# A change to a kernel

A Trainium2 kernel in raw Bass. Each change is traced through the code before it is run; then its result is given, and at the end why.

## The inputs

From the reference program:

~~~python
kernel_name = 'mk_gnn_resnorm_d2_gnn_r8_8e4340'
~~~

The reference program's inputs, by name, type and shape:

~~~text
x: float32 [6250, 256]
src: int32 [106250]
dst: int32 [106250]
edge_attr_256: float32 [106250, 256]
L0_gnn_W1: float32 [256, 256]
L0_gnn_b1: float32 [256]
L0_gnn_W2: float32 [256, 256]
L0_gnn_b2: float32 [256]
L0_gnn_bn1_gamma: float32 [256]
L0_gnn_bn1_beta: float32 [256]
L0_gnn_bn1_mean: float32 [256]
L0_gnn_bn1_var: float32 [256]
L0_gnn_bn2_gamma: float32 [256]
L0_gnn_bn2_beta: float32 [256]
L0_gnn_bn2_mean: float32 [256]
L0_gnn_bn2_var: float32 [256]
L1_gnn_W1m: float32 [256, 256]
L1_gnn_b1m: float32 [256]
L1_gnn_W2m: float32 [256, 256]
L1_gnn_b2m: float32 [256]
L1_gnn_W1u: float32 [256, 512]
L1_gnn_b1u: float32 [512]
L1_gnn_W2u: float32 [512, 256]
L1_gnn_b2u: float32 [256]
L1_gnn_gamma: float32 [256]
L1_gnn_beta: float32 [256]
~~~

## The kernel

This version passes the check below. Parts that the changes do not touch are left out, as marked.

~~~python
from collections import namedtuple
from contextlib import ExitStack
import numpy as np
import concourse.bass as bass
from concourse import mybir
ALU = mybir.AluOpType
ACT = mybir.ActivationFunctionType
AX_X = mybir.AxisListType.X
F32 = mybir.dt.float32
F32R = mybir.dt.float32r
I32 = mybir.dt.int32
P = 128
D = 256
KD = D // P
TILES = 8
PAIRS = TILES // 2
GROUP = TILES * P
WIN = 80
CHUNK = 242
BLK = 2
ROUND = 16
PER_ROUND = ROUND // PAIRS
ERING = 8
AHEAD = 3
ZBANKS = 4
EPS = 1e-5
OUTSIDE = -1.0e6
RSQRT_GUESS = 1597463007.0
VT = ["L0_b1", "L0_b2", "bn1_gamma", "bn1_beta", "bn1_mean", "bn1_var",
      "bn2_gamma", "bn2_beta", "bn2_mean", "bn2_var", "b2m", "b2u", "b1u_lo", "b1u_hi"]
VR = ["b1m", "gamma", "beta"]
A_AT, B_AT = 24, 30
STAGES_A = dict(xt=-10, xc=0, h=0, f=1, z1=2, d0=1, d1=2, d2=3, g=4, z2=5, t=7, u=8, uT=9, st=11, dev0=12, dev1=13,
                x1=14, x1T=15, xa=15, xb=16, x1Ts=17, xab=18, y0=18, y1=18, yr=20, y=22)
STAGES_B = dict(xa=0, xb=8, q=0, v0=3, g0=4, v1=7, g=8, w0=11, w1=12, r=13, dev0=16, dev1=17, t=20, s=21, ss=24,
# ... lines 36 to 38 left out
NO = -10 ** 6
LAST_A = dict(
    xc=(None, None, -10, -3, -3), h=(None, None, -10, -2, 1), f=(None, None, -10, -2, 1), z1=(None, None, -9, -2, 1),
    d0=(None, None, -9, NO, NO), d1=(None, None, -8, NO, NO), d2=(None, None, -7, NO, NO),
    g=(None, None, -8, -1, 2), z2=(None, None, -7, -1, 3), t=(None, None, -5, 0, 4), u=(None, None, -5, 0, 4),
    uT=(None, None, -5, 0, 5), st=(None, -14, -4, 2, 6), dev0=(None, -13, -4, NO, NO), dev1=(None, -12, -3, NO, NO),
    x1=(None, -12, -3, 3, 8), x1T=(None, -11, -2, 2, 7), x1Ts=(None, -10, -1, 3, 6), y0=(None, -9, 0, 6, 8),
    y1=(None, -9, 4, NO, NO), yr=(None, -8, 7, 9, 11), xa=(None, -10, 12, 13, 14), xb=(None, -9, 12, 13, 14),
    degrees=(NO, NO, NO, 15, 16), xab=(None, -6, 12, 13, 14), y=(None, -4, 7, 9, 11))
LAST_B = dict(
    xa=(None, None, -11, 0, 0), xb=(None, None, -11, 0, 0), q=(None, None, -10, -2, 1), v0=(None, -15, -6, 1, 5),
    g0=(None, -16, -8, -1, 3), v1=(None, -12, -4, 4, 5), g=(None, -14, -6, 2, 4), w0=(None, -10, -2, 6, 7),
    w1=(None, -9, -1, NO, NO), r=(None, -11, -3, 2, 4), dev0=(None, -10, NO, NO, NO), dev1=(None, -9, NO, NO, NO),
    t=(None, -8, -1, 2, 4), s=(None, -7, 0, 3, 6), ss=(-12, -6, 0, 3, 6), nb=(NO, 0, 2, NO, NO),
    o=(-8, 1, 5, NO, NO), rows=(NO, NO, NO, 5, 7), out=(-4, 4, 6, 7, 8))
# ... lines 54 to 60 stand in the diff
def rounds(eng, body, first, stop, last):
    for i in range(first):
        for s in range(ROUND):
            body(i, s)
    with eng.Fori(0, stop - first) as r:
        for s in range(ROUND):
            body(r + first, s)
    for n in range(stop * ROUND, last + 1):
        body(n // ROUND, n % ROUND)
def groups(eng, body, first, stop):
    for i in range(first):
        for q in range(PER_ROUND):
            body(i, q)
    with eng.Fori(0, stop - first) as r:
        for q in range(PER_ROUND):
            body(r + first, q)
def known(n):
    return isinstance(n, int)
def build(nc, x, xT, src, dst, edge, edgeT, w1T, w2T, w1m, w2mT, w1u, w2u, vt, vr, out):
    N = x.shape[0]
    E = edge.shape[0]
    full = E // GROUP
    G = -(-E // GROUP)
    M = G * PAIRS
    repeated = G * GROUP - E
    NW = -(-N // WIN)
    NPAD = N + WIN
    R = N // CHUNK
    ROUNDS = R + 1
    left = N - R * CHUNK
    C = R + 2
    H2 = w1u.shape[1]
    KH = H2 // P
    TURN = 512 - (KD + 1) * WIN
    assert M == ROUND * ROUNDS and G > full and KH == 2 * KD and G <= P and CHUNK % 2 == 0 and N % 4 == 2
    assert ENDING < left and left - ENDING <= P
    chunks = [(c * CHUNK, CHUNK) for c in range(R)] + [(R * CHUNK, left - ENDING), (N - ENDING, ENDING)]
# ... lines 98 to 101 left out
    def due(stage, at, stages, last, i, s):
        places = last.get(stage, (None,) * 5)
# ... lines 104 to 124 left out
    def nodes(c):
        n0, w = span(c)
        return slice(n0, n0 + w) if known(c) else bass.ds(n0, w)
# ... lines 128 to 135 left out
    with ExitStack() as ctx:
        def sb(name, shape, dt=F32):
            return ctx.enter_context(nc.sbuf_tensor(name, shape, dt))
        def sem(name):
            return ctx.enter_context(nc.semaphore(name))
        def sems(name, n):
            return [sem(f"{name}{i}") for i in range(n)]
        bank = [ctx.enter_context(nc.psum_tensor(f"bank{i}", [P, 512], F32)) for i in range(8)]
        acc = sb("acc", [P, KD + 1, NPAD])
        e_all = sb("e_all", [P, ERING, 2 * D])
# ... lines 146 to 148 left out
        m_all = sb("m_all", [P, ROUND, 2, D + 4])
        m_sb = [m_all[:, s, :, 0:D] for s in range(ROUND)]
        with ExitStack() as first:
            def sb_first(name, shape):
                return first.enter_context(nc.sbuf_tensor(name, shape, F32))
            ez_sb = [sb_first(f"ez{s}", [P, KD, AHEAD * P]) for s in range(2)]
            zc_sb = [sb_first(f"zc{s}", [P, AHEAD * D]) for s in range(2)]
            w1T_sb, w2T_sb = sb_first("w1T_sb", [P, KD, D]), sb_first("w2T_sb", [P, KD, D])
        m_hi, m_lo = ([sb(f"{n}{j}", [P, 2 * D], F32R) for j in range(ZBANKS)] for n in ("m_hi", "m_lo"))
        src_p, src_u = sb("src_p", [P, TILES, G], I32), sb("src_u", [P, TILES, G], I32)
        rel_p, rel_u = sb("rel_p", [P, TILES, G]), sb("rel_u", [P, TILES, G])
        src_0 = sb("src_0", [P, 2, TILES], I32)
        sel = [sb(f"sel{s}", [P, TILES, P], F32R) for s in range(2)]
        sum_n = [sb(f"sum_n{s}", [WIN, D + 1]) for s in range(2)]
        win_i = sb("win_i", [1, G], I32)
        win_bc = sb("win_bc", [P, G])
        iota_i = sb("iota_i", [P, WIN], I32)
        iota = sb("iota", [P, WIN])
        place = sb("place", [P, 1], I32)
        repeat, win_col = sb("repeat", [P, 1]), sb("win_col", [P, 1])
        extent = sb("extent", [P, 4])
        general = sb("general", [P, 1], I32)
        rel_k = sb("rel_k", [P, TILES])
        zero = sb("zero", [P, 1])
        eps, root = sb("eps", [P, 2 * BLK]), sb("root", [P, 2 * BLK])
        ones = sb("ones", [P, P])
        ident = sb("ident", [P, P])
        w1m_sb = sb("w1m_sb", [P, KD, D])
        w2u_sb = sb("w2u_sb", [P, KH, D])
        xt_x = w2u_sb[:, 0:KD, 0:left]
        wmu_sb = sb("wmu_sb", [P, KD, H2])
        bmu_hi, bmu_lo = (sb(n, [1, H2], F32R) for n in ("bmu_hi", "bmu_lo"))
        vt_sb = sb("vt_sb", [P, len(VT), KD])
        vr_sb = sb("vr_sb", [P, len(VR) + 1, D])
        bn_v, bn_r, bn_t2 = (sb(n, [P, 2 * KD]) for n in ("bn_v", "bn_r", "bn_t2"))
        bn_s, bn_c, bn_t = (sb(n, [P, 2, KD]) for n in ("bn_s", "bn_c", "bn_t"))
        st_n = sb("st_n", [P, BLK, 6])
        mv_n = sb("mv_n", [P, 2 * BLK, 2])
        ve_n, rs_n, nt_n = (sb(n, [P, 2 * BLK]) for n in ("ve_n", "rs_n", "nt_n"))
        nb_n = sb("nb_n", [P, BLK])
        small_n = Small(st_n, mv_n, ve_n, rs_n, nt_n, nb_n)
        some, some_x = sb("some", [1, CHUNK], F32R), sb("some_x", [1, left], F32R)
        small_x = [Small(sb(f"st_x{e}", [P, 1, 6]), sb(f"mv_x{e}", [P, 2, 2]), sb(f"ve_x{e}", [P, 2]),
                         sb(f"rs_x{e}", [P, 2]), sb(f"nt_x{e}", [P, 2]), sb(f"nb_x{e}", [P, 1])) for e in range(2)]
        node = sb("node", [P, 11, 2 * D])
        def by_feature(i, of=KD):
            half = node[:, i:i + of // KD, 0:KD * CHUNK]
            return half.rearrange("p a (k n) -> p a k n", n=CHUNK)
# ... lines 197 to 203 left out
        nodes_b = Tiles_b(q_n, g2_n, r_n, s_n, o_n, xa_l, xb_l, some)
        last_b = Tiles_b(q_n, g2_n, r_n, by_node(6), by_node(6), by_node(7), by_node(8), some)
# ... lines 206 to 209 left out
        def tiles_a(c):
# ... lines 211 to 213 left out
            n0 = chunks[c][0] - R * CHUNK
            h, xc, f, u = (message_slot(e, i) for i in range(4))
            x1, xa, xb = (m_all[:, i, e:e + 1, 0:D] for i in (12, 13, 14))
            return Tiles_a(xt_x[:, :, n0:n0 + chunks[c][1]], h, xc, f, f, u, x1, xc, message_rows(e, 4, 1), xa, xb)
        def degree_rows(c):
            n0 = chunks[c][0] - R * CHUNK
            return m_all[:, 15, :, n0:n0 + chunks[c][1]]
        def tiles_b(c):
# ... lines 222 to 224 left out
            n0 = chunks[c][0] - R * CHUNK
            g2 = m_all[:, 6 * e + 1:6 * e + 3, :, 0:chunks[c][1]]
            return Tiles_b(message_slot(e, 0), g2, message_rows(e, 3, 0), message_rows(e, 3, 1), message_rows(e, 4, 0),
                           message_rows(e, 4, 1), message_rows(e, 5, 0), some_x[:, n0:n0 + chunks[c][1]])
# ... lines 229 to 234 left out
        w1u_sb = node[:, 7:9, :]
# ... lines 236 to 238 left out
        def vec(name, k):
            return vt_sb[:, VT.index(name), k:k + 1]
        def row(name, rows, blocks):
            i = len(VR) if name == "b2u" else VR.index(name)
            return vr_sb[0:rows, i, :].unsqueeze(1).broadcast_to([rows, blocks, D])
        win_in, vt_in, w1m_in, consts_in = map(sem, ("win_in", "vt_in", "w1m_in", "consts_in"))
        src_first, ends_in = sem("src_first"), sems("ends_in", 2)
        consts_made = sem("consts_made")
        tiny = sem("tiny")
        win_ready, win_spread, extent_ready, counted, general_made = map(
            sem, ("win_ready", "win_spread", "extent_ready", "counted", "general_made"))
        ends_ready, lists_turned, lists_made = map(sem, ("ends_ready", "lists_turned", "lists_made"))
        bn_made, acc_zero, w_fused, w_kept = map(sem, ("bn_made", "acc_zero", "w_fused", "w_kept"))
        e_in, m_in = sems("e_in", ERING), sems("m_in", ROUND)
        ez_in, z_out = sems("ez_in", 2), sems("z_out", 2)
        z_ahead0, z_ahead, z_kept0, z_kept, z_put = map(sem, ("z_ahead0", "z_ahead", "z_kept0", "z_kept", "z_put"))
        e_moved = sem("e_moved")
        added, act_made, act_high, act_low, z_made = map(sem, ("added", "act_made", "act_high", "act_low", "z_made"))
        sel_made, pair_summed, sum_copied, sum_turned, acc_done = map(
            sem, ("sel_made", "pair_summed", "sum_copied", "sum_turned", "acc_done"))
        waited = sem("waited")
        gen_go, gen_added, gen_rel, gen_sel, gen_seg, gen_copied, gen_turned, gen_acc = map(
            sem, ("gen_go", "gen_added", "gen_rel", "gen_sel", "gen_seg", "gen_copied", "gen_turned", "gen_acc"))
        (xt_in, a_h, a_xc, a_f, a_z1, a_g, a_z2, a_t, a_u, a_uT, a_rs, a_x1, a_x1T, a_x1Ts, a_xab, a_y, a_yr, a_clear,
         a_dev, xab_out, y_out) = map(sem, (
            "xt_in", "a_h", "a_xc", "a_f", "a_z1", "a_g", "a_z2", "a_t", "a_u", "a_uT", "a_rs", "a_x1", "a_x1T",
            "a_x1Ts", "a_xab", "a_y", "a_yr", "a_clear", "a_dev", "xab_out", "y_out"))
        (xa_in, xb_in, b_q, b_v0, b_v, b_g0, b_g, b_w, b_r, b_s, b_nb, b_o, b_dev, o_out) = map(sem, (
            "xa_in", "xb_in", "b_q", "b_v0", "b_v", "b_g0", "b_g", "b_w", "b_r", "b_s", "b_nb", "b_o", "b_dev", "o_out"))
        xt_x_in, w2u_in = sem("xt_x_in"), sem("w2u_in")
        xa_x_in, xb_x_in, x_dev = sems("xa_x_in", 3), sems("xb_x_in", 3), sems("x_dev", 2)
        eps_added, rooted, x_x1, x_o = map(sem, ("eps_added", "rooted", "x_x1", "x_o"))
        def dev_a(c):
            return (x_dev[c - R], 0) if ending(c) else (a_dev, DEV_A * c)
        def dev_b(c):
            return (x_dev[c - R], 4) if ending(c) else (b_dev, DEV_B * c)
# ... lines 275 to 277 left out
        def edge_rows(n):
            g, j = divmod(n, PAIRS)
            rows = edge[first_edge(g):first_edge(g) + GROUP, :].rearrange("(p u) d -> p u d", u=TILES)
            return rows[:, 2 * j:2 * j + 2, :]
        def edge_columns(g, first, last):
            e0 = first_edge(g)
            return edgeT[:, e0 + first * P:e0 + last * P].rearrange("(k p) e -> p k e", p=P)
# ... lines 285 to 290 left out
        def z_bank(s):
            return bank[4 + s % ZBANKS]
        def e_bank(s):
            return bank[4 + s % 2]
        ahead_bank = bank[6:8]
        def node_bank(c, i):
            return bank[(4 + 2 * (c - R) if ending(c) else 2) + i]
        def v_bank(c, half):
            return bank[4 + 2 * (c - R) + half if ending(c) else 3]
# ... lines 300 to 313 left out
        def _(sp):
            sp.dma_start(src_0[:], src[0:2 * GROUP].rearrange("(g p u) -> p g u", p=P, u=TILES)).then_inc(src_first, 16)
            sp.dma_start(vt_sb[:], vt).then_inc(vt_in, 16)
            for n in range(ERING):
# ... lines 318 to 320 left out
                if n in (1, 5):
                    g = n // PAIRS
                    sp.dma_start(ez_sb[g][:], edge_columns(g, TILES - AHEAD, TILES)).then_inc(ez_in[g], 16)
# ... lines 324 to 338 left out
            def edges_first(n):
# ... lines 340 to 347 left out
                if j == 3 and 1 <= g <= G:
                    sp.wait_ge(z_kept0, g)
                    sp.wait_ge(z_kept, g)
# ... lines 351 to 359 left out
            def node_a(i, s):
                if (i, s) == (0, ROUND - 1):
                    sp.dma_start(xt_x, xT.rearrange("(k p) n -> p k n", p=P)[:, :, R * CHUNK:N]).then_inc(xt_x_in, 16)
# ... lines 363 to 369 left out
                for c in due_a("xab", i, s):
                    rows, t = rows_of(c)[0], tiles_a(c)
                    sp.wait_ge(a_xab, 2 * (c + 1))
                    sp.dma_start(node_rows(xa_dram, c), t.xa[0:rows, :, :]).then_inc(xab_out, 16)
                    sp.dma_start(node_rows(xb_dram, c), t.xb[0:rows, :, :]).then_inc(xab_out, 16)
# ... lines 375 to 377 left out
            def node_b(i, s):
                for c in due_b("xa", i, s):
# ... lines 380 to 388 left out
                    sp.dma_start(t.xa[0:rows, :, :], node_rows(xa_dram, c)).then_inc(loaded, 16)
                for c in due_b("xb", i, s):
# ... lines 391 to 394 left out
                    sp.dma_start(t.xb[0:rows, :, :], node_rows(xb_dram, c)).then_inc(loaded, 16)
# ... lines 396 to 434 left out
        def _(pool):
# ... lines 436 to 443 left out
            pool.iota(iota_i[:], pattern=[[1, WIN]], base=0, channel_multiplier=0).then_inc(consts_made, 1)
            pool.iota(place[:], pattern=[[1, 1]], base=0, channel_multiplier=1).then_inc(consts_made, 1)
# ... lines 446 to 478 left out
            rows = CHUNK // BLK
# ... lines 480 to 490 left out
        def _(act):
            whole = full // 16 * 16
            for i, array in enumerate((dst, src)):
                for g0, g1 in ((0, whole), (whole, full)):
                    act.dma_start(ends_i[i][g0:g1, :], array[g0 * GROUP:g1 * GROUP].rearrange("(g e) -> g e", e=GROUP)
# ... lines 496 to 503 left out
            act.copy(acc[:], zero[:].unsqueeze(2).broadcast_to([P, KD + 1, NPAD])).then_inc(acc_zero, 1)
# ... lines 505 to 507 left out
            def keep_weights():
                act.wait_ge(w_fused, 1)
                for k in range(KD):
                    act.copy(wmu_sb[:, k, :], bank[2 + k][:]).then_inc(w_kept, 1)
            def keep_bias():
                act.wait_ge(w_fused, 2)
                act.copy(bmu_hi[:], bank[2][0:1, :]).then_inc(w_kept, 1)
            def node_a(i, s):
                for c in due_a("xc", i, s):
                    w, t = span(c)[1], tiles_a(c)
                    if ending(c):
                        act.wait_ge(xt_x_in, 16)
                        act.wait_ge(pair_summed, M - PAIRS)
# ... lines 521 to 536 left out
                for c in due_a("g", i, s):
# ... lines 538 to 541 left out
                    for k in range(KD):
                        last = act.activation(t.g[:, k, 0:w], node_bank(c, 0)[:, k * CHUNK:k * CHUNK + w], ACT.Gelu,
                                              bias=vec("L0_b1", k))
                    last.then_inc(a_g, 1)
                for c in due_a("x1", i, s):
# ... lines 547 to 553 left out
                    for b in range(blocks):
                        last = act.activation(t.x1[0:rows, b, :], node_bank(c, 1)[0:rows, b * D:(b + 1) * D], ACT.Identity,
                                              bias=m.nb[0:rows, b:b + 1], scale=m.rs[0:rows, b:b + 1])
# ... lines 557 to 586 left out
            def move_edges(i, s):
# ... lines 588 to 590 left out
                act.copy(e_bank(s)[:], e_all[:, s % ERING, :]).then_inc(e_moved, 1)
# ... lines 592 to 594 left out
            def keep_two(i, q):
# ... lines 596 to 598 left out
                act.copy(zc_sb[q % 2][:, 0:2 * D], ahead_bank[0][:]).then_inc(z_kept0, 1)
            def keep_third(i, q):
                act.wait_ge(z_ahead, PER_ROUND * i + q + 1)
                act.copy(zc_sb[q % 2][:, 2 * D:3 * D], ahead_bank[1][:, 0:D]).then_inc(z_kept, 1)
            def put_z(i, s, taken):
# ... lines 604 to 609 left out
                act.copy(z_bank(s)[:, lo:2 * D], e_all[:, s % ERING, lo:2 * D]).then_inc(z_put, 1)
# ... lines 611 to 616 left out
            def copy_sums(first, i, q):
                h = PER_ROUND * i + q
                act.wait_ge(pair_summed, first + PAIRS * h + PAIRS)
                if not (known(h) and first == 0 and h < 2):
                    act.wait_ge(sum_turned, first // PAIRS + h - 1)
                act.copy(sum_n[q % 2][:], bank[q % 2][0:WIN, 0:D + 1]).then_inc(sum_copied, 1)
            def first_pass(i, s):
                if not known(i) or i * ROUND + s < M:
                    relu(i, s)
                after = (i, s + 2) if s + 2 < ROUND else (i + 1, s + 2 - ROUND)
# ... lines 627 to 634 left out
                before = (i, q - 1) if q else (i - 1, PER_ROUND - 1)
# ... lines 636 to 647 left out
            def second_pass(i, s):
# ... lines 649 to 655 left out
                before = (i, q - 2) if q >= 2 else (i - 1, q - 2 + PER_ROUND)
# ... lines 657 to 687 left out
        def _(pe):
            def turn_ends(i, by_place, to):
                rows = ends_f[i].rearrange("g (p u) -> g u p" if by_place else "g (u p) -> g u p", u=TILES)
                for u in range(TILES):
                    last = pe.transpose(bank[to + u // 4][:, u % 4 * G:(u % 4 + 1) * G], rows[:, u, :], ident[0:G, 0:G])
# ... lines 693 to 697 left out
            pe.matmul(bank[4][:, 0:1], ones[:], extent[:, 2:3], start=True, stop=True).then_inc(counted, 1)
# ... lines 699 to 706 left out
            def fuse_weights():
                pe.wait_ge(consts_in, 16 * 6)
                for i in range(KD):
                    for k in range(KD):
                        last = pe.matmul(bank[2 + i][:], w2mT_sb[:, k, i * P:(i + 1) * P], w1u_sb[:, k, :],
                                         start=(k == 0), stop=(k == KD - 1))
                last.then_inc(w_fused, 1)
            def fuse_bias():
                pe.wait_ge(vt_in, 16)
                pe.wait_ge(w_kept, KD)
                for k in range(KD):
                    pe.matmul(bank[2][0:1, :], vec("b2m", k), w1u_sb[:, k, :], start=(k == 0), stop=(k == KD - 1))
                pe.matmul(bank[3][:, 0:D], ones[0:1, :], b2u_row[:].rearrange("a k p -> a (k p)"), start=True, stop=True
                          ).then_inc(w_fused, 1)
            def dense(psum, weights, values, w):
                for i in range(KD):
                    for k in range(KD):
                        last = pe.matmul(psum[:, i * CHUNK:i * CHUNK + w], weights[:, k, i * P:(i + 1) * P],
                                         values[:, k, 0:w], start=(k == 0), stop=(k == KD - 1))
                return last
            def node_a(i, s):
                for c in due_a("z1", i, s):
# ... lines 729 to 736 left out
                    else:
                        pe.wait_ge(w_kept, KD + 3)
# ... lines 739 to 742 left out
                for c in due_a("uT", i, s):
                    rows, blocks = rows_of(c)
                    pe.wait_ge(a_u, c + 1)
                    if ending(c):
                        if c == R:
                            pe.wait_ge(added, M)
                        else:
                            pe.wait_ge(z_kept, G)
# ... lines 751 to 757 left out
                for c in due_a("x1T", i, s):
# ... lines 759 to 763 left out
                    for b in range(blocks):
                        for k in range(KD):
                            last = pe.transpose(node_bank(c, 1)[:, k * CHUNK + b * rows:k * CHUNK + (b + 1) * rows],
# ... lines 767 to 778 left out
            def node_b(i, s):
                for half, (stage, made) in enumerate((("v0", b_v0), ("v1", b_v))):
                    for c in due_b(stage, i, s):
# ... lines 782 to 787 left out
                                pe.wait_ge(b_r, c)
                        for f in range(KD):
                            psum = v_bank(c, half)[:, f * CHUNK:f * CHUNK + w]
                            m = slice((half * KD + f) * P, (half * KD + f + 1) * P)
                            for k in range(KD):
                                pe.matmul(psum, wmu_sb[:, k, m], t.q[:, k, 0:w], start=(k == 0), stop=False)
                            pe.matmul(psum, bmu_lo[:, m], t.some[:, 0:w], start=False, stop=False)
                            last = pe.matmul(psum, bmu_hi[:, m], t.some[:, 0:w], start=False, stop=True)
                        last.then_inc(made, 1)
                for b in range(BLK):
                    for c in due_b(("w0", "w1")[b], i, s):
                        rows, blocks = rows_of(c)
                        if b == 0:
                            pe.wait_ge(b_g, c + 1)
# ... lines 802 to 809 left out
            def turn_sums(psum, sums, degrees):
                for k in range(KD):
                    last = pe.matmul(psum[:, TURN + k * WIN:TURN + (k + 1) * WIN], sums[:, k * P:(k + 1) * P],
                                     ident[0:WIN, 0:WIN], start=True, stop=True, is_transpose=True, skip_group_check=True)
                if degrees:
                    last = pe.matmul(psum[:, TURN + KD * WIN:512], sums[:, D:D + 1].broadcast_to([WIN, P]),
                                     ident[0:WIN, 0:WIN], start=True, stop=True, skip_group_check=True)
                return last
            def tile_sums(psum, selection, slot, u):
                return pe.matmul(psum[:, 0:D + 1], selection[:, u, :].bitcast(F32), m_all[:, slot, u % 2, 0:D + 1],
                                 start=(u == 0), stop=(u == TILES - 1), skip_group_check=True)
            def sum_all_windows(h, q):
                pe.sem_inc(gen_go, 1)
                with pe.Fori(0, NW) as k:
                    n = h * NW + k
                    pe.wait_ge(gen_sel, n + 1)
                    pe.wait_ge(gen_acc, n + 1)
                    for u in range(TILES):
                        last = tile_sums(bank[0], sel[0], PAIRS * q + u // 2, u)
                    last.then_inc(gen_seg, 1)
                    pe.wait_ge(gen_copied, n + 1)
# ... lines 831 to 841 stand in the diff
                                     w1m_sb[:, k, :], start=(k == 0), stop=(k == KD - 1))
                if a:
                    last.then_inc(z_ahead if a == AHEAD - 1 else z_ahead0, 1)
            def sums(i, s):
# ... lines 846 to 848 left out
                if j == 0:
                    pe.wait_ge(sel_made, g + 1)
                    if not (known(g) and g < 2):
                        pe.wait_ge(acc_done, g - 1)
                for u in (2 * j, 2 * j + 1):
                    last = tile_sums(bank[q % 2], sel[q % 2], s, u)
                last.then_inc(pair_summed, 1)
            def turn_group(first, i, q):
                h = first + PER_ROUND * i + q
# ... lines 858 to 863 stand in the diff
                if not (known(i) and ROUND * i + s < ZBANKS):
                    pe.wait_ge(taken, ROUND * i + s - ZBANKS + 1)
# ... lines 866 to 870 left out
            def sums_split(i, s):
# ... lines 872 to 874 left out
                if j == 0:
                    pe.wait_ge(sel_made, h + 1)
# ... lines 877 to 880 left out
                for t in range(2):
                    u = 2 * j + t
                    for part in (m_lo, m_hi):
                        last = pe.matmul(bank[q % 2][:, 0:D], sel[q % 2][:, u, :], part[s % ZBANKS][:, t * D:(t + 1) * D],
                                         start=(u == 0 and part is m_lo), stop=(u == TILES - 1 and part is m_hi),
                                         skip_group_check=True)
                last.then_inc(pair_summed, 1)
            def first_pass(i, s):
                q, j = divmod(s, PAIRS)
# ... lines 890 to 898 stand in the diff
                    turn_group(0, *before)
                if known(i) and i * ROUND + s == M:
                    turn_group(0, *before)
# ... lines 902 to 907 left out
            def second_pass(i, s):
# ... lines 909 to 914 left out
                before = (i, 0) if q == 3 else (i - 1, q + 1)
                if j == 0 and (not known(i) or 0 <= PER_ROUND * before[0] + before[1] < G - LAST_SUMS):
                    turn_group(G, *before)
                if last_group(TURNS, i, s):
                    turn_group(G, *last_group(TURNS, i, s))
# ... lines 920 to 926 stand in the diff
                for j in range(3):
                    product(i, PAIRS * q + j, gen_added)
                pe.wait_ge(act_made, M + ROUND * i + PAIRS * (q + 1))
                sum_all_windows(G + PER_ROUND * i + q, q)
            def banks_left():
# ... lines 932 to 934 left out
                pe.wait_ge(z_kept, G)
            with pe.If(is_general > 0):
                pe.wait_ge(win_ready, 1)
                pe.matmul(bank[0][:, 0:G], ones[0:1, :], win_f[:], start=True, stop=True).then_inc(win_spread, 1)
# ... lines 939 to 950 left out
        def _(dve):
            steps = [0]
            def link(instruction):
                steps[0] += 1
                instruction.then_inc(tiny, 1)
                dve.wait_ge(tiny, steps[0])
# ... lines 957 to 969 left out
            dve.memset(zero[:], 0.0).then_inc(acc_zero, 1)
            for s in range(2):
                dve.memset(sel[s][:, :, WIN:P].bitcast(F32), 0.0)
            dve.memset(m_all[:, :, :, D:D + 1], 1.0)
            dve.memset(extent[:], 0.0)
            link(dve.memset(ones[:], 1.0))
            dve.sem_inc(gen_acc, 1)
            dve.memset(late[:, 0:need[0]], 0.0)
            for c in range(C - 1):
                if need[c] < need[c + 1]:
# ... lines 980 to 983 left out
            link(dve.tensor_copy(bn_t2[:, 0:KD], vt_sb[:, var_at[0], :]))
            link(dve.tensor_copy(bn_t2[:, KD:2 * KD], vt_sb[:, var_at[1], :]))
            for step in rsqrt_guess(bn_r[:], bn_v[:], bn_t2[:], bn_t2[:]):
                link(step)
            for _ in range(3):
                for step in newton(bn_r[:], bn_v[:], bn_t2[:]):
                    link(step)
            link(dve.tensor_tensor(bn_s[:, 0, :], bn_r[:, 0:KD], v["bn1_gamma"], ALU.mult))
            link(dve.tensor_tensor(bn_s[:, 1, :], bn_r[:, KD:2 * KD], v["bn2_gamma"], ALU.mult))
            link(dve.tensor_tensor(bn_t[:, 0, :], bn_s[:, 0, :], v["bn1_mean"], ALU.mult))
            link(dve.tensor_tensor(bn_c[:, 0, :], v["bn1_beta"], bn_t[:, 0, :], ALU.subtract))
            link(dve.tensor_tensor(bn_t[:, 1, :], v["L0_b2"], v["bn2_mean"], ALU.subtract))
            link(dve.tensor_tensor(bn_t[:, 1, :], bn_t[:, 1, :], bn_s[:, 1, :], ALU.mult))
# ... lines 997 to 999 left out
            dve.tensor_copy(iota[:], iota_i[:])
            link(dve.tensor_scalar(repeat[:], place[:], float(full), OUTSIDE, ALU.is_equal, ALU.mult))
            dve.wait_ge(ends_in[0], 48)
            link(dve.tensor_copy(ends_f[0], ends_i[0]))
            link(dve.tensor_copy(win_col[0:G, :], ends_f[0][:, 0:1]))
            link(dve.tensor_scalar(ends_f[0], ends_f[0], win_col[0:G, :], None, ALU.subtract))
            dve.tensor_reduce(extent[0:G, 0:1], ends_f[0], AX_X, ALU.min)
            link(dve.tensor_reduce(extent[0:G, 1:2], ends_f[0], AX_X, ALU.max))
# ... lines 1008 to 1013 left out
            link(dve.tensor_tensor(late[:], late[:], win_f[:], ALU.subtract))
            link(dve.tensor_reduce(late[:, 0:1], late[:], AX_X, ALU.max))
            link(dve.tensor_scalar(late[:, 0:1], late[:, 0:1], 0.0, None, ALU.is_gt))
            link(dve.tensor_scalar(extent[:, 3:4], extent[:, 1:2], float(WIN - 1), None, ALU.is_gt))
            link(dve.tensor_scalar(extent[:, 0:1], extent[:, 0:1], 0.0, None, ALU.is_lt))
            link(dve.tensor_tensor(extent[:, 2:3], extent[:, 0:1], extent[:, 3:4], ALU.max))
# ... lines 1020 to 1023 left out
            dve.tensor_scalar(general[:], bank[4][:, 0:1], 1.0, None, ALU.min).then_inc(general_made, 1)
            for i, (to, at) in enumerate(((rel_p, 0), (src_p, 2), (rel_u, 6), (src_u, 0))):
                dve.wait_ge(lists_turned, i + 1)
                for half in range(2):
                    last = dve.tensor_copy(to[:, 4 * half:4 * half + 4, :],
# ... lines 1029 to 1049 stand in the diff
                                  ALU.add).then_inc(done, 1)
            def accumulate_group(first, i, q, rows):
                h = first + PER_ROUND * i + q
                g = PER_ROUND * i + q
                w = dve.value_load(win_i[0:1, g:g + 1] if known(g) else win_i[0:1, bass.ds(g, 1)], min_val=0, max_val=N - 1)
                dve.wait_ge(sum_turned, h + 1)
                if not (known(h) and h < 1):
                    dve.wait_ge(acc_done, h)
                accumulate(bank[2 if first else q % 2], w, rows, acc_done)
            def all_windows(rel, first, i, q, rows):
                g = PER_ROUND * i + q
# ... lines 1061 to 1072 stand in the diff
                    dve.tensor_copy(sum_n[0][:], bank[0][0:WIN, 0:D + 1]).then_inc(gen_copied, 1)
                    dve.wait_ge(gen_turned, n + 1)
                    accumulate(bank[0], k * WIN, rows, gen_acc)
# ... lines 1076 to 1092 left out
            def low_part(i, s):
                dve.wait_ge(act_high, ROUND * i + s + 1)
                dve.wait_ge(act_made, M + ROUND * i + s + 1)
                dve.tensor_tensor(m_lo[s % ZBANKS][:], z_bank(s)[:], m_hi[s % ZBANKS][:].bitcast(F32), ALU.subtract
# ... lines 1097 to 1105 left out
            def deviation(m, rows, first, at):
                y, v, t = m.rs[0:rows, at], m.ve[0:rows, at], m.nt[0:rows, at]
                if first:
# ... lines 1109 to 1121 left out
            def node_a(i, s):
                for c in due_a("h", i, s):
# ... lines 1124 to 1132 left out
                    dve.scalar_tensor_tensor(out=t.h[:, :, 0:w], in0=t.xt[:, :, 0:w], scalar=2.0,
                                             in1=acc[:, 0:KD, nodes(c)], op0=ALU.mult, op1=ALU.add).then_inc(a_h, 1)
# ... lines 1135 to 1152 left out
                for c in due_a("u", i, s):
# ... lines 1154 to 1157 left out
                    for k in range(KD):
                        last = dve.scalar_tensor_tensor(out=t.u[:, k, 0:w], in0=t.h[:, k, 0:w], scalar=bn_s[:, 1, k:k + 1],
# ... lines 1160 to 1177 left out
                for c in due_a("x1", i, s):
                    if ending(c):
# ... lines 1180 to 1182 left out
                        dve.tensor_scalar(tiles_a(c).x1[0:rows, 0, :], node_bank(c, 1)[0:rows, 0:D], m.mv[0:rows, 0, 0:1],
                                          m.rs[0:rows, 0:1], ALU.subtract, ALU.mult).then_inc(x_x1, 1)
# ... lines 1185 to 1192 left out
                for stage, name in (("xa", "b2u"), ("xb", "beta")):
                    for c in due_a(stage, i, s):
# ... lines 1195 to 1201 left out
                        to = t.xa if name == "b2u" else t.xb
                        dve.tensor_tensor(to[0:rows, :, :], t.x1[0:rows, :, :], row(name, rows, blocks), ALU.add
                                          ).then_inc(a_xab, 1)
                for c in due_a("degrees", i, s):
                    degrees, (dev, n) = degree_rows(c), dev_a(c)
                    dve.wait_ge(pair_summed, M)
                    chain(dve.tensor_scalar(degrees[:, 0, :], acc[:, KD, nodes(c)], 1.0, None, ALU.max), dev, n + 3)
                    chain(dve.reciprocal(degrees[:, 1, :], degrees[:, 0, :]), dev, n + 4)
                    clear(c, degrees[:, 1, :])
            def node_b(i, s):
                for c in due_b("q", i, s):
                    w, t = span(c)[1], tiles_b(c)
                    if later(c):
                        dve.wait_ge(b_v, c)
                    dve.wait_ge(acc_done, G + groups_needed(c))
                    over_degree = acc[:, KD:KD + 1, nodes(c)]
                    dve.tensor_scalar(t.some[:, 0:w], acc[0:1, KD, nodes(c)], 0.0, None, ALU.is_gt)
                    dve.tensor_tensor(t.q[:, :, 0:w], acc[:, 0:KD, nodes(c)],
                                      over_degree.broadcast_to([P, KD, w]), ALU.mult).then_inc(b_q, 1)
                for c in due_b("nb", i, s):
                    rows, blocks = rows_of(c)
                    dve.wait_ge(rooted, 3 if c == R - 2 else 4)
                    if c == R - 1:
                        dve.wait_ge(b_o, c)
                    negative_mean(small(c), rows, slice(BLK, 2 * BLK)).then_inc(b_nb, 1)
                for c in due_b("r", i, s):
# ... lines 1228 to 1235 left out
                    dve.tensor_tensor(t.r[0:rows, :, :],
                                      w_bank(c)[0:rows, 0:blocks * D].rearrange("p (b d) -> p b d", d=D),
                                      t.xa[0:rows, :, :], ALU.add).then_inc(b_r, 1)
# ... lines 1239 to 1241 left out
                for stage, first in (("dev0", True), ("dev1", False)):
                    for c in due_b(stage, i, s):
                        (rows, blocks), (dev, n), m = rows_of(c), dev_b(c), small(c)
                        alone = known(c) and c == 0
                        for k, step in enumerate(deviation(m, rows, first, slice(0, blocks if alone else 2 * blocks))):
                            chain(step, dev, n + (3 if first else 9) + k)
                        if not first and not alone:
# ... lines 1249 to 1251 left out
                for c in due_b("t", i, s):
                    (rows, blocks), t, (dev, n) = rows_of(c), tiles_b(c), dev_b(c)
                    for b in range(blocks):
                        last = dve.scalar_tensor_tensor(out=t.r[0:rows, b, :], in0=t.r[0:rows, b, :],
                                                        scalar=small(c).mv[0:rows, b, 0:1],
                                                        in1=vr_sb[0:rows, VR.index("gamma"), :],
                                                        op0=ALU.subtract, op1=ALU.mult)
                    chain(last, dev, n + (3 if apart_b(c) else 15))
                for c in due_b("s", i, s):
# ... lines 1261 to 1268 left out
                    for b in range(blocks):
                        last = dve.scalar_tensor_tensor(out=t.s[0:rows, b, :], in0=t.r[0:rows, b, :],
# ... lines 1271 to 1281 left out
                for c in due_b("rows", i, s):
# ... lines 1283 to 1285 left out
                    dve.tensor_scalar(t.o[0:rows, 0, :], t.s[0:rows, 0, :], m.mv[0:rows, 1, 0:1], m.rs[0:rows, 1:2],
                                      ALU.subtract, ALU.mult).then_inc(x_o, 1)
# ... lines 1288 to 1291 left out
            def second_pass_general(i, q):
                for j in range(PAIRS):
                    add_rows(i, PAIRS * q + j, False, gen_added)
                all_windows(rel_u, G, i, q, KD)
                dve.sem_inc(added, PAIRS)
            def first_pass(i, s):
# ... lines 1298 to 1300 left out
                before = (i, q - 1) if q else (i - 1, PER_ROUND - 1)
                if j == 3 and (not known(i) or 0 <= PER_ROUND * before[0] + before[1] < G - PER_ROUND):
                    accumulate_group(0, *before, KD + 1)
                if known(i) and G - PER_ROUND <= PER_ROUND * before[0] + before[1] < G:
                    if j == (1 if PER_ROUND * before[0] + before[1] == G - 1 else 2):
                        accumulate_group(0, *before, KD + 1)
                after = (i, q + 1) if q + 1 < PER_ROUND else (i + 1, 0)
                if j == 2 and (not known(i) or PER_ROUND * after[0] + after[1] < G):
                    selection(rel_p, 0, *after)
# ... lines 1310 to 1312 left out
            def second_pass(i, s):
                q, j = divmod(s, PAIRS)
                if not known(i) or i * ROUND + s < M:
                    add_rows(i, s, True, added)
# ... lines 1317 to 1327 stand in the diff
            def node_tiles_left():
                dve.wait_ge(a_clear, C)
                dve.wait_ge(a_xc, C)
# ... lines 1331 to 1336 stand in the diff
                link(dve.tensor_copy(win_bc[:], bank[0][:, 0:G]))
                keep_rest()
                groups(dve, first_pass_general, 1, ROUNDS)
                rounds(dve, node_a, *LOOP_A, A_END)
                node_tiles_left()
                groups(dve, second_pass_general, 1, ROUNDS)
                rounds(dve, node_b, *LOOP_B, B_END)
            with dve.Else():
# ... lines 1345 to 1350 stand in the diff
    from concourse.bass_utils import run_bass_kernel_spmd
    a = {k: np.asarray(v) for k, v in inputs.items()}
    names = {"L0_b1": "L0_gnn_b1", "L0_b2": "L0_gnn_b2", "b2m": "L1_gnn_b2m", "b2u": "L1_gnn_b2u"}
# ... lines 1354 to 1371 left out
~~~

## The check

Each version is built for the chip and then run in the instruction-level simulator with its race detector on. The run must end, and the outputs must be finite and agree with the reference within bounds. A version can fail by a data race, a semaphore race, a deadlock, NaN or inf, wrong values, a read of memory that it has not written, or a refusal by the build. The simulator fills memory that was never written with NaN and refuses most reads of bytes that still belong to an earlier tile.

## Change 1, to the kernel above

~~~diff
--- before.py
+++ after.py
@@ -54,7 +54,7 @@
 LAST_SUMS = 7
 COPIES = (None, -16, -15, -11, -7, -3, 0)
 TURNS = (-16, -12, -10, -7, -3, 1, 4)
-ADDITIONS = (-16, -15, -13, -10, -6, -2, 1)
+ADDITIONS = (None, -15, -13, -10, -6, -2, 1)
 Tiles_a = namedtuple("Tiles_a", "xt h xc f g u x1 x1T y xa xb")
 Tiles_b = namedtuple("Tiles_b", "q g2 r s o xa xb some")
 Small = namedtuple("Small", "st mv ve rs nt nb")
@@ -831,11 +831,14 @@
                     turn_sums(bank[0], sum_n[0], True).then_inc(gen_turned, 1)
                 pe.wait_ge(gen_seg, (h + 1) * NW)
                 pe.sem_inc(pair_summed, PAIRS)
-            def ahead(i, q, a):
+            def ahead(i, q, a, fast):
                 if a == 0:
                     pe.wait_ge(ez_in[q % 2], ez_used(i, q))
                 if a != 1 and not (known(i) and PER_ROUND * i + q < 1):
                     pe.wait_ge(z_kept if a else z_kept0, PER_ROUND * i + q)
+                if fast and a == AHEAD - 1:
+                    g = PER_ROUND * i + q
+                    pe.wait_ge(sel_made, min(g + 2, G) if known(g) else g + 2)
                 for k in range(KD):
                     last = pe.matmul(ahead_bank[a // 2][:, a % 2 * D:(a % 2 + 1) * D],
                                      ez_sb[q % 2][:, k, a * P:(a + 1) * P],
@@ -858,6 +861,7 @@
                 pe.wait_ge(sum_copied, h + 1)
                 if first:
                     pe.wait_ge(acc_done, h)
+                    pe.wait_ge(sel_made, min(h + 3, 2 * G) if known(h) else h + 3)
                 turn_sums(bank[2 if first else q % 2], sum_n[q % 2], first == 0).then_inc(sum_turned, 1)
             def product(i, s, taken):
                 pe.wait_ge(e_in[s % ERING], e_used_again(i, s))
@@ -890,9 +894,9 @@
                 if not known(i) or i * ROUND + s < M:
                     if known(i) and PER_ROUND * i + q == G - 1:
                         if j < 3:
-                            ahead(i, q, (0, 2, 1)[j])
+                            ahead(i, q, (0, 2, 1)[j], True)
                     elif j != 1:
-                        ahead(i, q, max(j - 1, 0))
+                        ahead(i, q, max(j - 1, 0), True)
                     sums(i, s)
                 before = (i, q - 1) if q else (i - 1, PER_ROUND - 1)
                 if j == 1 and (not known(i) or 0 <= PER_ROUND * before[0] + before[1] < G - 1):
@@ -920,7 +924,7 @@
                 node_b(i, s)
             def sums_general(i, q):
                 for a in range(AHEAD):
-                    ahead(i, q, a)
+                    ahead(i, q, a, False)
                 pe.wait_ge(act_made, ROUND * i + PAIRS * (q + 1))
                 sum_all_windows(PER_ROUND * i + q, q)
             def products_general(i, q):
@@ -1029,21 +1033,27 @@
                                            bank[at + half][:, 0:4 * G].rearrange("p (u g) -> p u g", g=G))
                 last.then_inc(lists_made, 1)
             dve.wait_ge(lists_made, 4)
+            link(dve.tensor_copy(bank[7][:, D:D + WIN], iota[:]))
             dve.wait_ge(general_made, 1)
             is_general = dve.value_load(general[0:1, 0:1], min_val=0, max_val=1)
             def keep_rest():
                 dve.wait_ge(w_kept, KD + 1)
                 dve.tensor_tensor(bmu_lo[:], bank[2][0:1, :], bmu_hi[:].bitcast(F32), ALU.subtract).then_inc(w_kept, 1)
                 dve.tensor_copy(vr_sb[:, len(VR), :], bank[3][:, 0:D]).then_inc(w_kept, 1)
-            def select(s, positions):
-                return dve.tensor_tensor(sel[s][:, :, 0:WIN], iota[:].unsqueeze(1).broadcast_to([P, TILES, WIN]),
+            def select(first, s, positions):
+                places = bank[2][:, 0:WIN] if first else bank[7][:, D:D + WIN]
+                return dve.tensor_tensor(sel[s][:, :, 0:WIN], places.unsqueeze(1).broadcast_to([P, TILES, WIN]),
                                          positions.broadcast_to([P, TILES, WIN]), ALU.is_equal)
             def selection(rel, first, i, q):
                 h = first + PER_ROUND * i + q
                 if not (known(h) and h < 2):
                     dve.wait_ge(pair_summed, PAIRS * h - PAIRS)
                 g = PER_ROUND * i + q
-                select(q % 2, rel[:, :, g:g + 1] if known(g) else rel[:, :, bass.ds(g, 1)]).then_inc(sel_made, 1)
+                if first and not (known(g) and g < 3):
+                    dve.wait_ge(sum_turned, h - 2)
+                if not first and not (known(g) and g < 2):
+                    dve.wait_ge(z_kept, g - 1)
+                select(first, q % 2, rel[:, :, g:g + 1] if known(g) else rel[:, :, bass.ds(g, 1)]).then_inc(sel_made, 1)
             def accumulate(psum, w, rows, done):
                 at_w = acc[:, 0:rows, bass.ds(w, WIN)]
                 dve.tensor_tensor(at_w, at_w, psum[:, TURN:TURN + rows * WIN].rearrange("p (k n) -> p k n", n=WIN),
@@ -1061,12 +1071,14 @@
                 h = first + g
                 if not (known(h) and h < 1):
                     dve.wait_ge(acc_done, h)
+                if not first:
+                    dve.wait_ge(z_kept, g + 1)
                 dve.tensor_tensor(rel_k[:], rel[:, :, bass.ds(g, 1)].rearrange("p u a -> p (u a)"),
                                   win_bc[:, bass.ds(g, 1)].broadcast_to([P, TILES]), ALU.add).then_inc(gen_rel, 1)
                 with dve.Fori(0, NW) as k:
                     n = h * NW + k
                     dve.wait_ge(gen_rel, h * (NW + 1) + k + 1)
-                    select(0, rel_k[:].unsqueeze(2)).then_inc(gen_sel, 1)
+                    select(first, 0, rel_k[:].unsqueeze(2)).then_inc(gen_sel, 1)
                     dve.wait_ge(gen_sel, n + 1)
                     dve.tensor_scalar(rel_k[:], rel_k[:], float(-WIN), None, ALU.add).then_inc(gen_rel, 1)
                     dve.wait_ge(gen_seg, n + 1)
@@ -1317,11 +1329,12 @@
                 earlier = (i, s - 1) if s else (i - 1, ROUND - 1)
                 if not known(i) or 0 <= ROUND * earlier[0] + earlier[1] < M:
                     low_part(*earlier)
-                if j == 0 and (not known(i) or PER_ROUND * i + q < G):
-                    selection(rel_u, G, i, q)
-                before = (i, 0) if q == 3 else (i - 1, q + 1)
-                if j == 1 and (not known(i) or 0 <= PER_ROUND * before[0] + before[1] < G - LAST_SUMS):
+                before = (i, q - 2) if q >= 2 else (i - 1, q - 2 + PER_ROUND)
+                if j == 3 and (not known(i) or 0 <= PER_ROUND * before[0] + before[1] < G - LAST_SUMS + 1):
                     accumulate_group(G, *before, KD)
+                after = (i, q + 1) if q + 1 < PER_ROUND else (i + 1, 0)
+                if j == 3 and (not known(i) or PER_ROUND * after[0] + after[1] < G):
+                    selection(rel_u, G, *after)
                 if last_group(ADDITIONS, i, s):
                     accumulate_group(G, *last_group(ADDITIONS, i, s), KD)
                 node_b(i, s)
@@ -1331,6 +1344,7 @@
                 dve.wait_ge(a_z1, C)
                 dve.wait_ge(a_z2, C)
                 dve.wait_ge(a_uT, C)
+                link(dve.tensor_copy(bank[2][:, 0:WIN], iota[:]))
             dve.wait_ge(acc_zero, 2)
             with dve.If(is_general > 0):
                 dve.wait_ge(win_spread, 1)
@@ -1345,6 +1359,7 @@
                 selection(rel_p, 0, 0, 0)
                 rounds(dve, first_pass, *LOOP_A, A_END)
                 node_tiles_left()
+                selection(rel_u, G, 0, 0)
                 rounds(dve, second_pass, *LOOP_B, B_END)
 def kernel(**inputs):
     import concourse.bacc as bacc
~~~

### Trace

1. Hunks in order.
 - `ADDITIONS` entry 0 changes from -16 to None.
 - `ahead` gains `fast` and a wait on `sel_made` before writing bank 7 (a=2).
 - `turn_group` for the second pass gains a wait on `sel_made` up to `h + 3`, capped at `2 * G`.
 - Two `ahead` call sites in PE `first_pass` pass True; `sums_general` passes False.
 - DVE copies `iota` into `bank[7][:, D:D + WIN]`. `select` reads its places from bank 7 (first pass) or `bank[2][:, 0:WIN]` (second pass). `selection` gains waits on `sum_turned` or `z_kept`.
 - `all_windows` waits on `z_kept` in the first pass and passes `first` on to `select`.
 - DVE `second_pass`: `accumulate_group` moves from j=1 of group t+3 to j=3 of group t+2, with its range one longer. The selection of group g moves from j=0 of g to j=3 of g-1.
 - `node_tiles_left` copies `iota` into bank 2.
 - `selection(rel_u, G, 0, 0)` is issued before the second pass.

2. Operand legality of the new `select`. One tensor comes from PSUM (fp32, 80 columns, broadcast) and `positions` comes from SBUF. The Trainium skill allows VectorE at most one PSUM tensor input, so this is legal. The two copies write 4-byte fp32 to PSUM, also legal. Bank 7 columns 256..335 and bank 2 columns 0..79 fit in 512 columns.

3. Do other writes destroy the constants? In the first pass `ahead` writes `ahead_bank[1]` only for a=2, columns 0:256. A matmul with `start=True` clears written-bits over the bank, not data, as the Trainium skill's PSUM page says. In the second pass `turn_sums(bank[2]...)` uses TURN = 512 - 240 = 272, so columns 272..431 without degrees. Columns 0..79 of bank 2 survive it. `w_bank` is defined in left-out lines. The v stage waits on `b_r`, which fits bank 3, but that definition is not visible.

4. Bank 7 collisions in the first pass: can PE write, or ACT read, while DVE reads? `ahead(g, 2)` waits `sel_made >= g+2`, so selections 0..g+1 are finished. Selection g+2 waits `z_kept >= g+1`, so the ACT copy `keep_third` of group g is finished.
 - g=0: selections 0 and 1 carry no `z_kept` wait, but `ahead(0, 2)` waits for 2 selections.
 - Middle, g=9: 11 selections, then the write, then the ACT copy (`z_kept` 10), then selection 11.
 - Last, g=G-1: min gives G, already met by the selection made at j=2 of group G-2; the a=2 product runs at j=1.
 Strict alternation holds, and no bank 7 collision appears.

5. Could that alternation hang? Selection g+1 sits at DVE j=2 of group g and waits `z_kept >= g`, fed by `ahead(g-1, 2)` at PE j=3 of group g-1. That needs selection g, from DVE j=2 of group g-1. Every edge points back in time. In the last group a=2 moves to j=1 and needs only selection G-1. No cycle.

6. Bank 7 is reused by ending chunk R+1 (`node_bank(c, 1)`). Its uT waits `z_kept >= G`, which follows all G first-pass selections. Bank 2 is refilled after `a_uT >= C`, which follows the z1 and z2 reads through a_g, a_t and a_u. Where the y stage puts its products is left out.

7. Bank 2 collisions in the second pass. The turn of group t (h = G+t) waits for selection t+2. Selection t+3 waits `sum_turned >= h'-2` with h' = G+t+3, that is G+t+1, so turn t is finished. The first three selections go unguarded, and turn 0 waits `sel_made >= G+3`. There is no collision here either, but DVE and PE now alternate strictly, so their positions in both queues must be walked.

8. Steady state, second pass. Selection g is at DVE step 4(g-1)+3 = 4g-1. It waits on turn g-3, which PE issues at j=0 of group g, step 4g. Accumulation of t is at DVE step 4t+11, against PE turn at 4t+12. Is a DVE step waiting on a later-numbered PE step harmful? PE `product(s)` needs only `taken` s-3, and q=0 against v0=3 shows PE's numbering about three ahead. So a lead of one step is harmless. Turn t needs selection t+2 at DVE step 4t+7, before accumulation t at 4t+11. The loop is consistent.

9. The drain of the pass, with steps relative to M. `ADDITIONS` holds groups G-7..G-1, confirmed by the loop bounds `G - LAST_SUMS` for turns and `G - LAST_SUMS + 1` for additions with entry 0 None. TURNS[0] = -16 equals 4(G-7)+12-M, so M is the base. The loop accumulates G-7 at DVE step -17. Each tail entry against the selection its turn needs:
 - G-6: addition at -15; its turn needs selection G-4, issued at j=3 of group G-5, step -17. Good.
 - G-5: addition at -13; its turn needs selection G-3, issued at j=3 of G-4, step -13. In `second_pass` the selection stands before `last_group(ADDITIONS...)`, so it is good by code order alone.
 - G-4: addition at -10; its turn needs selection G-2, issued at j=3 of G-3, whose steps are -12..-9, so step -9. That is after the addition.

10. Follow G-4 with values. At step -10 DVE runs `accumulate_group(G, G-4)` with h = 2G-4 and executes `dve.wait_ge(sum_turned, h + 1)` = 2G-3. Only `turn_group` for h = 2G-4 supplies that increment. Before it, PE executes `pe.wait_ge(sel_made, min(h + 3, 2 * G))` = 2G-1. Selections issued by DVE up to then: G in the first pass, one before the second pass, and one at j=3 of each of groups 0..G-4, which is G-3 more. The sum is 2G-2. The missing one follows the blocked wait on DVE's own in-order queue, at step -9. PE waits for DVE and DVE for PE.

11. Is there an escape? No other instruction increments `sel_made`: general selection uses `gen_sel`. The cap 2G does not lower 2G-1. The old code issued selection G-2 at -8 without harm, because turns did not then wait on selections. G-3 repeats the fault: addition at -6, selection G-1 at -5, wait 2G.

12. Remaining places. In the general path the `z_kept >= g+1` wait precedes each window loop, and the general sums do not pass through the second-pass `turn_group`. So the new cycle lies in the ordinary path only, which the check's inputs normally take.

13. Weighing. Bank alternation is sound in both passes, operands are legal, and the constants survive in the visible lines as long as they are read. The cycle in steps 9 and 10 is independent of timing and is met near the end of the second pass. The residual doubt is the left-out body of `last_group`, though several constants agree on its meaning. The forecast is a deadlock between DVE's addition of group G-4 and PE's turn of it.

Verdict before the run: it deadlocks (chance of passing: 6 in 100).

### Result

The version deadlocked.

~~~text
DeadlockException: Deadlock detected!
simulate(): machine quiescent with 23 timeline(s) still parked — deadlock:
  The program has branches, so an instruction said to be still to come may never run.
  Core 0: DVE is stuck at I-20191 (EventSemaphore, just before kernel.py:1045): tiny (Sem108) is 34 and must be >= 36. DVE I-17352 (TensorCopy, kernel.py:1351) would have added 1, but DVE has gone past it and it hasn't run.
  Core 0: ACT is stuck at I-13077 (Activation, kernel.py:615): added (Sem155) is 416 and must be >= 417. DVE I-20195 (TensorTensor, kernel.py:1104) would add 1, but comes 3 instructions after I-20191, where DVE is stuck; 95 more instructions would add to it.
  Core 0: SP is stuck at I-4486 (DMACopy, kernel.py:333): z_put (Sem153) is 0 and must be >= 1. ACT I-13081 (TensorCopy, kernel.py:610) would add 1, but comes 3 instructions after I-13077, where ACT is stuck
~~~

## Trying a fix

DVE holds tiny at 34 and needs 36 just before the `select` of `selection(rel_u, G, 0, 0)`; ACT's `added` 416 of 417 and SP's `z_put` follow from that. `link` counts in Python while both branches are built. Counting back from 36 leaves 33 common links, then `win_bc` 34, the general `node_tiles_left` 35 and its `Else` copy 36. The ordinary run skips two: 33 + 1 = 34. The new bank 2 link caused this. Its copy needs a completion count independent of the branch, hence a separate semaphore. Steps 9 to 11 find a second, later cycle: additions G-4 and G-3 precede selections G-2 and G-1, which their turns await. Moving the additions could strand `q`, likely due at -10; from h = 2G-4 the turn should await h + 2.

~~~diff
--- before.py
+++ after.py
@@ -258,4 +258,5 @@
             sem, ("sel_made", "pair_summed", "sum_copied", "sum_turned", "acc_done"))
         waited = sem("waited")
+        places_made = sem("places_made")
         gen_go, gen_added, gen_rel, gen_sel, gen_seg, gen_copied, gen_turned, gen_acc = map(
             sem, ("gen_go", "gen_added", "gen_rel", "gen_sel", "gen_seg", "gen_copied", "gen_turned", "gen_acc"))
@@ -862,5 +863,5 @@
                 if first:
                     pe.wait_ge(acc_done, h)
-                    pe.wait_ge(sel_made, min(h + 3, 2 * G) if known(h) else h + 3)
+                    pe.wait_ge(sel_made, min(h + 2 if h >= 2 * G - 4 else h + 3, 2 * G) if known(h) else h + 3)
                 turn_sums(bank[2 if first else q % 2], sum_n[q % 2], first == 0).then_inc(sum_turned, 1)
             def product(i, s, taken):
@@ -1345,5 +1346,6 @@
                 dve.wait_ge(a_z2, C)
                 dve.wait_ge(a_uT, C)
-                link(dve.tensor_copy(bank[2][:, 0:WIN], iota[:]))
+                dve.tensor_copy(bank[2][:, 0:WIN], iota[:]).then_inc(places_made, 1)
+                dve.wait_ge(places_made, 1)
             dve.wait_ge(acc_zero, 2)
             with dve.If(is_general > 0):
~~~

Either branch now raises `places_made` once before its wait. In the drain, turn G-4 needs 2G-2 selections, all issued by -13; additions G-4 and G-3 then place their turns before selections G-2 and G-1 on DVE's queue, while the next turn waits for each selection, so bank 2 still alternates. One more semaphore should fit. Left-out bank uses, `last_group` and the first execution of the second pass are the remaining risks. Chance of passing: 77 in 100.

The patched version passed the check.

The run confirms that the patched version gets past `selection(rel_u, G, 0, 0)` and completes; it was not run on a chip. `places_made` cures the fault and gives up no overlap or part of the change. The `h + 2` hunk was not tested alone, so the cycle of steps 9 to 11 is not proven. It rests on the left-out `last_group`, and the remark on `q` is a guess at `due`.

## Why change 1 failed

The deciding rule comes from the code and the message: a wait's target fixed at build time must be reachable by the increments of the branch that runs. In the original, the printed `Else` path makes no `link` after the branch, so the over-count was harmless.

A chip would hang too: the wait cannot be met, and the Trainium skill's page on debugging hangs names unsatisfiable semaphore waits as a usual cause.

The trace in hindsight. The outcome was reached by a wrong cause: no step examined `link` in `node_tiles_left`.

Step 13 is false: the deadlock is not "met near the end of the second pass". `added` stood at 416, so the second pass had added nothing. Step 12 overstates one point: in `all_windows` the `z_kept` wait stands under `if not first`, so it precedes only the window loops of the first pass.

Steps 9 to 11 recount correctly: G + 1 + (G-3) = 2G-2 selections against 2G-1 needed, with selection G-2 at -9 after the addition at -10. That looks like a second, later fault, but it rests on `last_group`, whose body is left out, and no run reached it unmended. The patched version leaves the additions where they are and lowers what the last turns await: turn G-4 then needs 2G-2.

The first result left the bank alternation of steps 4 to 8 only partly tested. The patched version ran both passes through without a reported race, with the waits of the last turns altered.

To carry over. When code that runs in one of two runtime branches, or after them, gains a wait whose target comes from a build-time counter, count the increments along each path separately: those traced in the branch that is not taken never arrive. A helper called from both branches is traced twice and counts twice.
